# A change to a kernel

A Trainium2 kernel in raw Bass. Each change is traced through the code before it is run; then its result is given, and at the end why.

## The inputs

From the reference program:

~~~python
kernel_name = 'mk_early_fusion_embed_d1_tok_img512_r4_985651'
~~~

The reference program's inputs, by name, type and shape:

~~~text
x: float32 [4, 512, 64, 2]
x_txt: int32 [4, 77]
mask_BS_f1_0: float32 [4, 77]
L0_tok_w1: float32 [64, 8]
L0_tok_w2: float32 [64, 8]
L0_tok_w3: float32 [64, 64]
L0_tok_w4: float32 [64, 8]
L0_tok_w5: float32 [64, 8]
L0_tok_w6: float32 [64, 64]
L0_tok_w7: float32 [64, 8]
L0_tok_w8: float32 [64, 8]
L0_tok_w9: float32 [64, 64]
L0_tok_w10: float32 [64, 8]
L0_tok_w11: float32 [64, 8]
L0_tok_w12: float32 [64, 64]
L0_tok_alpha: float32 [1]
L0_tok_gamma: float32 [1]
L0_txt_item_emb: float32 [100001, 128]
L0_txt_pos_emb: float32 [200, 128]
L0_txt_Wq: float32 [4, 128, 128]
L0_txt_bq: float32 [4, 128]
L0_txt_Wk: float32 [4, 128, 128]
L0_txt_bk: float32 [4, 128]
L0_txt_Wv: float32 [4, 128, 128]
L0_txt_bv: float32 [4, 128]
L0_txt_Wo: float32 [4, 128, 128]
L0_txt_bo: float32 [4, 128]
L0_txt_ln1_g: float32 [4, 128]
L0_txt_ln1_b: float32 [4, 128]
L0_txt_ln2_g: float32 [4, 128]
L0_txt_ln2_b: float32 [4, 128]
L0_txt_W1: float32 [4, 128, 512]
L0_txt_b1: float32 [4, 512]
L0_txt_W2: float32 [4, 512, 128]
L0_txt_b2: float32 [4, 128]
L0_txt_lnf_g: float32 [128]
L0_txt_lnf_b: float32 [128]
L0_attn_W_q: float32 [128, 128]
L0_attn_W_k: float32 [128, 128]
L0_attn_W_v: float32 [512, 128]
L0_attn_W_out: float32 [128, 512]
L0_ffn_ln_g: float32 [128]
L0_ffn_ln_b: float32 [128]
L0_ffn_Wq: float32 [128, 128]
L0_ffn_Wk: float32 [128, 128]
L0_ffn_Wv: float32 [128, 128]
L0_ffn_Wo: float32 [128, 128]
L0_ffn_qn_g: float32 [64]
L0_ffn_kn_g: float32 [64]
L0_ffn_gate_W: float32 [128, 8]
L0_ffn_gate_b: float32 [8]
L0_ffn_W1: float32 [8, 128, 512]
L0_ffn_b1: float32 [8, 512]
L0_ffn_W2: float32 [8, 512, 128]
L0_ffn_b2: float32 [8, 128]
~~~

## The kernel

This version passes the check below. Parts that the changes do not touch are left out, as marked.

~~~python
from contextlib import ExitStack
import concourse.bass as bass
from concourse import mybir
F32 = mybir.dt.float32
F32R = mybir.dt.float32r
BF16 = mybir.dt.bfloat16
I32 = mybir.dt.int32
U32 = mybir.dt.uint32
ALU = mybir.AluOpType
ACT = mybir.ActivationFunctionType
AX = mybir.AxisListType
P = 128
BATCH, TOK, CH = 4, 512, 64
TXT = 77
D = 2 * CH
TT = TOK // P
TILES = TT + 1
T = TOK + TXT
ROWS = [P] * TT + [TXT]
NEG = -1.0e30
DQ = CH // 8
UNITS = 4 * TT
LAYERS, HEADS, HD, FF = 4, 8, 16, 512
SEQ4 = BATCH * TXT
KT = FF // P
LH, LD, LV = 8, 16, 64
# ... lines 27 to 32 left out
TILES_ALL = BATCH * TILES
# ... lines 34 to 43 left out
def fusion_kernel(nc, A, out):
    ctx = ExitStack()
    with ctx:
# ... lines 47 to 50 left out
        TP = TILES * P
# ... lines 52 to 67 left out
        hmask = sb("hmask", [P, HEADS])
# ... lines 69 to 77 left out
        rs_l = sb("rs_l", [P, TILES_ALL])
        nb_l = sb("nb_l", [P, TILES_ALL])
# ... lines 80 to 88 left out
        sT = sb("sT", [P, 2, TP])
# ... lines 90 to 93 left out
        ones = sb("ones", [P, T])
# ... lines 95 to 121 left out
        q_high = sb1("q_high", [P, TOK], F32R)
        k_high = sb1("k_high", [P, TOK], F32R)
        w_tv = sb1("w_tv", [P, 4 * CH])
        xT = sb1("xT", [P, TOK])
        qT = sb1("qT", [P, TOK], F32R)
        kT = sb1("kT", [P, TOK], F32R)
        v_tok = sb1("v_tok", [P, TT, 4 * CH])
        prob = sb1("prob", [P, 2, TOK])
        probT = sb1("probT", [P, 2, TOK])
# ... lines 131 to 167 left out
        gact = sb1("gact", [P, KT, SEQ4])
        w1_raw = sb1("w1_raw", [P, 2, EF])
        first_half.close()
        y_all = sb("y_all", [P, POS])
        y_h = sb("y_h", [P, POS], F32R)
        y_l = sb("y_l", [P, POS], F32R)
        linear_part = ExitStack()
        def sb2(name, shape, dt=F32):
# ... lines 176 to 182 stand in the diff
        lktok = sb2("lktok", [P, 2, TT, P])
        lden = sb2("lden", [P, 2, TILES, LH])
        lrexp = sb2("lrexp", [P, 2, TILES, LH, LD])
        lqbd = sb2("lqbd", [P, 2, 2, P])
        la = sb2("la", [P, 2, LH, P])
        lo = sb2("lo", [P, 2, 4, P])
        lsbd = sb2("lsbd", [P, 2, LH * LV])
        linear_part.close()
# ... lines 191 to 196 left out
        BANK_LQ, BANK_LTXT, BANK_LK, BANK_LV = 0, 1, 2, 3
        COL_LK, COL_LQ = P, 2 * P
# ... lines 199 to 204 left out
        fq = sb3("fq", [P, 2, FH, T])
        fk = sb3("fk", [P, 2, T])
        fp = sb3("fp", [P, 2, T])
        fpn = sb3("fpn", [P, 2, T])
# ... lines 209 to 212 left out
        foT = sb3("foT", [P, 2, T])
        attention_part.close()
        hid = sb("hid", [P, 4, TOK])
        hid_h = sb("hid_h", [P, 2, EK, TOK], F32R)
        hid_l = sb("hid_l", [P, 2, EK, TOK], F32R)
        gated = sb("gated", [P, 2, TOK])
        acc = sb("acc", [P, TOK])
# ... lines 220 to 223 left out
        ps = ctx.enter_context(nc.psum_tensor("ps", [P, 8, 512], F32))
        psf = ps[:, :, :].rearrange("p b n -> p (b n)")
        def banks(first, width, rows_=P):
            return psf[0:rows_, first * 512:first * 512 + width]
        S = {}
        for n in ("""const_pool x_loaded qk_weights qk_repeated qk_high params txt_ids txt_embed params_later setup_psum setup_done
# ... lines 230 to 236 left out
                  stat_tok rstd_lin stat_h rstd_h
# ... lines 238 to 259 left out
        def nth(turn, per_turn, k):
            return turn * per_turn + k
        def add_bias(pool, rows_, l):
            pool.tensor_tensor(tx_res[:, :, :], tx[:, :, :],
                               rows_[:, bass.ds(l, 1), :].broadcast_to([TXT, BATCH, D]), ALU.add).then_inc(S["tx_resid"], 1)
        @block.sync
        def _(sp):
# ... lines 267 to 278 left out
            def param(dst, src):
                sp.dma_start(dst, src).then_inc(S["params"], 16)
# ... lines 281 to 288 left out
            def later(dst, src):
                sp.dma_start(dst, src).then_inc(S["params_later"], 16)
# ... lines 291 to 295 left out
            def layer_weights(l, first=False):
                for dst, src, loaded, used, per in (
# ... lines 298 to 309 left out
                    sp.dma_start(dst, s).then_inc(S[loaded], 16)
# ... lines 311 to 321 left out
            def load(signal, dst, src):
                sp.dma_start(dst, src).then_inc(S[signal], 16)
# ... lines 324 to 349 left out
            def spread_gates(c, first=False):
                for e in range(E):
                    if not first:
                        sp.wait_ge(S["acc_used"], nth(c, E, e + 1 - E))
                    sp.dma_start(gate_b[:, e, :], gimg_rows[e:e + 1, bass.ds(c * TOK, TOK)].partition_broadcast(P)).then_inc(gate_in[e], 16)
            def store_chunk(b):
                sp.wait_ge(S["chunk_done"], nth(b, 1, 1))
                sp.dma_start(out[bass.ds(b, 1), 0:TOK, :].rearrange("a (t p) c -> p (a t) c", p=P), seq[:, bass.ds(b * TILES, TT), :]).then_inc(S["stored"], 16)
# ... lines 358 to 366 left out
            for b, r0, tile_, p0, n in TXT_PIECES:
                sp.dma_start(out[b, TOK + r0:TOK + r0 + n, :], txt_acc[p0:p0 + n, tile_, :]).then_inc(S["stored"], 16)
            sp.wait_ge(S["stored"], 16 * (BATCH + len(TXT_PIECES)))
        @block.gpsimd
        def _(pool):
# ... lines 372 to 402 left out
            pool.memset(ones[:, :], 1.0)
            pool.memset(causal01[:, :], 1.0)
            pool.memset(sT[:, :, :], 0.0)
# ... lines 406 to 414 left out
            pool.affine_select(out=hmask[:, :], in_=hmask[:, :], compare_op=ALU.is_ge, fill=0.0,
                               base=0, pattern=[[-HD, HEADS]], channel_multiplier=1)
            pool.drain()
            pool.affine_select(out=hmask[:, :], in_=hmask[:, :], compare_op=ALU.is_gt, fill=0.0,
                               base=HD, pattern=[[HD, HEADS]], channel_multiplier=-1)
            pool.drain().then_inc(S["const_pool"], 1)
            def rstd_txt(turn, k):
                pool.wait_ge(S["tx_stat"], nth(turn, 2, k))
                pool.tensor_tensor(tx_ve[:, :], tx_mv[:, :, 1], eps[0:TXT, 0:BATCH], ALU.add)
                pool.drain()
                pool.tensor_tensor(tx_rs[:, :], tx_ve[:, :], neghalf[0:TXT, 0:BATCH], ALU.pow).then_inc(S["tx_rstd"], 1)
            def deviations(tiles, n):
                pool.tensor_tensor(va_l[:, tiles], mv_l[:, tiles, 1], eps[:, 0:n], ALU.add)
                pool.tensor_tensor(nb_l[:, tiles], mv_l[:, tiles, 0], minus[:, 0:n], ALU.mult)
                pool.drain()
                pool.tensor_tensor(rs_l[:, tiles], va_l[:, tiles], neghalf[:, 0:n], ALU.pow)
                pool.drain()
                pool.tensor_tensor(nb_l[:, tiles], nb_l[:, tiles], rs_l[:, tiles], ALU.mult).then_inc(S["rstd_lin"], 1)
# ... lines 433 to 441 left out
                pool.tensor_tensor(w1_l[:, experts, :], w1_raw[:, :, :], w1_h[:, experts, :].bitcast(F32), ALU.subtract).then_inc(S["e_split"], 1)
                pool.wait_ge(S["stat_tok"], nth(l, 1, 1))
                tiles = bass.ds(l * TILES, TT)
                deviations(tiles, TT)
                rstd_txt(l, 3)
            pool.wait_ge(S["stat_tok"], BATCH + 1)
            deviations(slice(TT, TILES_ALL, TILES), BATCH)
            with pool.Fori(0, PAIRS) as p:
# ... lines 450 to 458 stand in the diff
                pool.wait_ge(S["stat_h"], nth(p, 1, 1))
                tiles = bass.ds(p * 2 * TILES, 2 * TILES)
                pool.tensor_tensor(va_f[:, tiles], mv_f[:, tiles, 1], eps[:, 0:2 * TILES], ALU.add)
                pool.drain()
                pool.tensor_tensor(rs_f[:, tiles], va_f[:, tiles], neghalf[:, 0:2 * TILES], ALU.pow)
                pool.drain()
                pool.tensor_tensor(vb_f[:, tiles], rs_f[:, tiles], rs_f[:, tiles], ALU.mult)
                pool.drain()
                pool.tensor_tensor(vb_f[:, tiles], vb_f[:, tiles], mv_f[:, tiles, 1], ALU.mult)
                pool.drain()
                pool.tensor_tensor(vb_f[:, tiles], vb_f[:, tiles], eps[:, 0:2 * TILES], ALU.add)
# ... lines 470 to 472 left out
                pool.tensor_tensor(rs_f[:, tiles], rs_f[:, tiles], va_f[:, tiles], ALU.mult)
                pool.tensor_tensor(nb_f[:, tiles], mv_f[:, tiles, 0], minus[:, 0:2 * TILES], ALU.mult)
                pool.drain()
                pool.tensor_tensor(nb_f[:, tiles], nb_f[:, tiles], rs_f[:, tiles], ALU.mult).then_inc(S["rstd_h"], 1)
            pool.wait_ge(S["block_params"], 16 * (6 + E))
            with pool.Fori(0, PAIRS) as p:
                for g, (t0, t1) in enumerate(CHUNKS):
                    for s in range(2):
                        pool.wait_ge(S["fa_ss"], nth(p, 2 * TILES, 2 * (t1 - 1) + s + 1))
                        pool.tensor_tensor(ss[:, s, t0:t1, :], ss[:, s, t0:t1, :], tiny[:, 0:4 * (t1 - t0)].rearrange("p (t h) -> p t h", h=4), ALU.add)
# ... lines 483 to 488 left out
                for s in range(2):
                    pool.wait_ge(S["y_high"], nth(p, 2, s + 1))
                    for cols in (bass.ds((2 * p + s) * TOK, TOK), bass.ds(BATCH * TOK + (2 * p + s) * TXT, TXT)):
                        op = pool.tensor_tensor(y_l[:, cols], y_all[:, cols], y_h[:, cols].bitcast(F32), ALU.subtract)
                    op.then_inc(S["y_split"], 1)
        @block.tensor
        def _(pe):
            def transpose(dst, src, rows_in):
                return pe.transpose(dst, src, ident[0:rows_in, 0:rows_in])
# ... lines 498 to 502 left out
            def tok_project_qk(b):
                pe.wait_ge(S["xT_ready"], nth(b, 1, 1))
                for k, bank in enumerate((BANK_Q, BANK_K)):
                    pe.matmul(ps[:, bank, :], w_qk[:, k, :, :].rearrange("p a r -> p (a r)"), xT[:, :], start=True, stop=True).then_inc(S["proj_full"], 1)
# ... lines 507 to 670 left out
            def turn_tiles(s, tiles):
                for i in tiles:
                    r = ROWS[i]
                    c0 = 4 * s * 512 + i * P
                    mm = transpose(psf[:, c0:c0 + r], xn[0:r, s, i, :], r)
                return mm
            BO, BS, BA = 0, 2, 4
            PAIR_ROWS = P // 4
            def la_scores(p, s, i):
                r = ROWS[i]
# ... lines 681 to 683 left out
                for g in range(4):
                    rows_ = slice(g * PAIR_ROWS, (g + 1) * PAIR_ROWS)
                    mm = pe.matmul(ps[0:r, BA + g, 0:2 * r], lk[rows_, s, i * P:i * P + r],
                                   lqbd[rows_, s, :, 0:r], start=True, stop=True)
                mm.then_inc(S["la_at"], 1)
            def la_outputs(p, s, i):
                r = ROWS[i]
                bank = BO + s
                if i >= 1:
                    pe.wait_ge(S["la_sbd"], nth(p, 2 * TT, 2 * (i - 1) + s + 1))
                    pe.wait_ge(S["seq_tile"], nth(p, 2 * TILES, 2 * (i - 1) + s + 1))
                    for g in range(4):
                        pe.matmul(ps[:, bank, g * r:(g + 1) * r], lsbd[:, s, g * P:(g + 1) * P], lq[:, s, i * P:i * P + r],
                                  start=(g == 0), stop=False, skip_group_check=True)
                pe.wait_ge(S["la_masked"], nth(p, 2 * TILES, 2 * i + s + 1))
                for h in range(LH):
                    p0, g = LV * (h % 2), h // 2
                    mm = pe.matmul(ps[p0:p0 + LV, bank, g * r:(g + 1) * r], lv[0:r, s, i, h * LV:(h + 1) * LV],
                                   la[0:r, s, h, 0:r], start=(i == 0 and h < 2), stop=True, skip_group_check=True)
                mm.then_inc(S["la_ot"], 1)
            def la_state(p, s, i):
                if i >= 1:
                    pe.wait_ge(S["la_sbd"], nth(p, 2 * TT, 2 * (i - 1) + s + 1))
                for g in range(4):
                    rows_ = slice(g * PAIR_ROWS, (g + 1) * PAIR_ROWS)
                    mm = pe.matmul(ps[rows_, BS + s, 0:2 * LV], lktok[:, s, i, rows_], lv[:, s, i, 2 * g * LV:2 * (g + 1) * LV],
                                   start=(i == 0), stop=(i == TT - 1), skip_group_check=True)
                mm.then_inc(S["la_state"], 1)
            def la_project(p, s, i):
                r = ROWS[i]
# ... lines 714 to 717 left out
                mm.then_inc(S["la_y"], 1)
            with pe.Fori(0, PAIRS) as p:
                for s in range(2):
                    pe.wait_ge(S["lin_free"], nth(p, 2, s + 1))
                    pe.wait_ge(S["la_norm"], nth(p, 4, s + 1))
                    turn_tiles(s, range(TT)).then_inc(S["la_normT"], 1)
                w_query, w_key = w_lT[:, 0:P], w_lT[:, P:2 * P]
                for s in range(2):
# ... lines 726 to 765 stand in the diff
                        for s in range(2):
                            la_project(p, s, i - 1)
                    la_scores(p, 1, i)
                    for s in range(2):
                        la_outputs(p, s, i)
                        if i < TT:
                            la_state(p, s, i)
                for s in range(2):
# ... lines 774 to 777 left out
            def fa_scores(p, n):
                i, h, s = units[n]
                r, width = ROWS[i], min((i + 1) * P, T)
# ... lines 781 to 787 left out
                c0 = 4 * s * 512 + i * P
                pe.matmul(psf[0:r, c0:c0 + r], identb[0:r, 0:r], causalb[0:r, 0:r],
# ... lines 790 to 792 left out
            def fa_turn(p, n):
                i, h, s = units[n]
                r = ROWS[i]
# ... lines 796 to 798 left out
                for j in range(i + 1):
                    c = ROWS[j]
                    mm = transpose(ps[0:c, 4 * s + 2, j * r:(j + 1) * r], fpn[0:r, s, j * P:j * P + c], r)
                mm.then_inc(S["fa_pt"], 1)
            def fa_values(p, n):
                i, h, s = units[n]
                r = ROWS[i]
# ... lines 806 to 809 left out
                for j in range(i + 1):
                    c = ROWS[j]
# ... lines 812 to 815 left out
            with pe.Fori(0, PAIRS) as p:
                for s in range(2):
                    pe.wait_ge(S["y_done"], nth(p, 2, s + 1))
                    pe.wait_ge(S["fa_xn"], nth(p, 2, s + 1))
                    turn_tiles(s, range(TILES)).then_inc(S["fa_xT"], 1)
# ... lines 821 to 828 left out
                for g, (t0, t1) in enumerate(CHUNKS):
                    for s in range(2):
                        pe.wait_ge(S["fa_norm"], nth(p, 4, 2 * g + s + 1))
                        for part in range(2):
                            for i in range(t0, t1):
                                r = ROWS[i]
                                c0 = (4 * s + 2 * part) * 512 + i * P
# ... lines 836 to 900 left out
        def _(dve):
# ... lines 902 to 909 left out
            def tok_queries_keys(b):
                for k, (dst, high, bank, ready) in enumerate(((qT, q_high, BANK_Q, "q_ready"), (kT, k_high, BANK_K, "k_ready"))):
                    dve.wait_ge(S["qk_high"], nth(b, 2, k + 1))
                    dve.scalar_tensor_tensor(dst[:, :], high[:, :].bitcast(F32), low_rows[:, k:k + 1], ps[:, bank, :],
                                             ALU.mult, ALU.add).then_inc(S[ready], 1)
# ... lines 915 to 920 left out
            def tok_out(b, n):
# ... lines 922 to 925 left out
                if a % 2 == 0:
                    dve.tensor_scalar(intra[:, s, :], o, rsum[:, n:n + 1], mix[:, s:s + 1], ALU.mult, ALU.mult).then_inc(S["out_done"], 1)
                else:
                    dst = seq[:, bass.ds(b * TILES + i, 1), s * CH:(s + 1) * CH]
                    dve.scalar_tensor_tensor(dst, o.unsqueeze(1), rsum[:, n:n + 1], intra[:, s, :].unsqueeze(1), ALU.mult, ALU.add).then_inc(S["out_done"], 1)
# ... lines 931 to 942 left out
            def scale_turned(l, k, g, c):
                dve.wait_ge(S["tx_normT"], nth(l, 2, k))
                dve.tensor_scalar(hT[:, :], ps[:, BANK_TX, 0:SEQ4], vcol[:, bass.ds(VEC[g] + l, 1)], vcol[:, bass.ds(VEC[c] + l, 1)],
                                  ALU.mult, ALU.add).then_inc(S["tx_hT"], 1)
            def txt_kbd(l, b):
                dve.scalar_tensor_tensor(
# ... lines 949 to 951 left out
                    hmask[:, :].unsqueeze(2).broadcast_to([P, HEADS, TXT]), ALU.add, ALU.mult).then_inc(S["tx_kbd"], 1)
# ... lines 953 to 959 left out
            def txt_shift(l, b):
# ... lines 961 to 964 left out
                dve.tensor_tensor(ts[:, b, :].rearrange("p (g h t) -> p g h t", g=2, h=HEADS // 2), scores,
                                  tnm[:, b, :].rearrange("p (g h) -> p g h", g=2).unsqueeze(3).broadcast_to([TXT, 2, HEADS // 2, TXT]),
                                  ALU.add).then_inc(S["tx_shift"], 1)
            def txt_context(l, b):
# ... lines 969 to 972 left out
                dve.tensor_tensor(tctx[:, b, :].rearrange("p (h d) -> p h d", h=HEADS), o[:, :, 0:HD],
                                  trs[:, b, :].unsqueeze(2).broadcast_to([TXT, HEADS, HD]), ALU.mult).then_inc(S["tx_ctx"], 1)
# ... lines 975 to 1029 left out
            dve.tensor_reduce(low_rows[:, :], low_sel[:, :, :], AX.X, ALU.add)
            dve.wait_ge(S["qk_weights"], 16 * 12)
            for part in range(3):
                cols = slice(part * DQ, (part + 1) * DQ)
                dve.tensor_scalar(w_qk[:, 0, :, cols], w_qk_in[:, 0, :, :], DQ ** -0.5, None, ALU.mult)
                dve.tensor_copy(w_qk[:, 1, :, cols], w_qk_in[:, 1, :, :])
# ... lines 1036 to 1039 left out
            dve.tensor_reduce(hpair[:, :], hmask[:, :].rearrange("p (g j) -> p j g", j=2), AX.X, ALU.add)
            dve.wait_ge(S["setup_psum"], 1)
            dve.tensor_copy(vcol[:, :], ps[:, 7, 0:NVEC[0]])
            dve.tensor_scalar(padrow[:, :, :], padrow[:, :, :], 0.0, NEG, ALU.is_equal, ALU.mult)
            dve.drain()
            dve.tensor_tensor(tmask[:, :, :], padrow[:, :, :], causal_t[:, :].unsqueeze(1).broadcast_to([TXT, BATCH, TXT]), ALU.add)
            dve.tensor_scalar(bq4[:, :], vcol[:, VEC["bq"]:VEC["bq"] + LAYERS], HD ** -0.5, None, ALU.mult)
            dve.wait_ge(S["txt_embed"], 16 * BATCH)
            dve.tensor_tensor(tx[:, :, :], tx[:, :, :], pos[:, :].unsqueeze(1).broadcast_to([TXT, BATCH, D]), ALU.add)
# ... lines 1049 to 1054 left out
            dve.drain()
            dve.tensor_tensor(tx_n[:, :, :], tx_n[:, :, :], lnf_g[:, :].unsqueeze(1).broadcast_to([TXT, BATCH, D]), ALU.mult)
            dve.drain()
            dve.tensor_tensor(seq[0:TXT, TT::TILES, :], tx_n[:, :, :], lnf_b[:, :].unsqueeze(1).broadcast_to([TXT, BATCH, D]), ALU.add)
            dve.drain()
            for b in range(BATCH):
                dve.bn_stats(st5[:, 0, b, :], seq[:, b * TILES + TT, :])
            dve.drain()
# ... lines 1063 to 1097 stand in the diff
                dve.tensor_tensor(la[0:r, s, :, 0:r].rearrange("p (g h) t -> p g h t", g=4),
                                  ps[0:r, 4:8, 0:2 * r].rearrange("p g (h t) -> p g h t", h=2),
                                  causal01[0:r, 0:r].unsqueeze(1).unsqueeze(1).broadcast_to([r, 4, 2, r]),
                                  ALU.mult).then_inc(S["la_masked"], 1)
            def la_keep_state(p, s, i):
                dve.wait_ge(S["la_state"], nth(p, 2 * TT, 2 * i + s + 1))
                dve.tensor_tensor(lsbd[:, s, :].rearrange("p (g h v) -> p g h v", g=4, h=2),
                                  ps[:, 2 + s, 0:2 * LV].rearrange("p (h v) -> p h v", h=2).unsqueeze(1).broadcast_to([P, 4, 2, LV]),
                                  hmask[:, :].rearrange("p (g h) -> p g h", g=4).unsqueeze(3).broadcast_to([P, 4, 2, LV]), ALU.mult).then_inc(S["la_sbd"], 1)
            def la_residual(p, s, i):
                r = ROWS[i]
                dve.wait_ge(S["la_y"], nth(p, 2 * TILES, 2 * i + s + 1))
# ... lines 1110 to 1124 stand in the diff
                        for s in range(2):
                            la_residual(p, s, i - 1)
                    la_mask(p, 1, i)
                    if i < TT:
                        for s in range(2):
                            la_keep_state(p, s, i)
                    if i >= 1:
                        dve.drain()
# ... lines 1133 to 1149 left out
            for h in range(FH):
                rows_ = slice(h * FD, (h + 1) * FD)
                dve.scalar_tensor_tensor(qkg[rows_, h:h + 1], vcol_f[rows_, VEC["qn"]:VEC["qn"] + 1], FD ** 0.5,
                                         vcol_f[rows_, VEC["kn"]:VEC["kn"] + 1], ALU.mult, ALU.mult)
            dve.drain()
            units = [(i, h, s) for i in TILE_ORDER for h in range(FH) for s in range(2)]
            def rowmax(p, n):
                i, h, s = units[n]
                r, width = ROWS[i], min((i + 1) * P, T)
                dve.wait_ge(S["fa_s"], nth(p, FU, n + 1))
                dve.tensor_reduce(fnm[0:r, n:n + 1], banks(4 * s, width, r), AX.X, ALU.max, negate=True).then_inc(S["fa_max"], 1)
            def scale(p, n):
                i, h, s = units[n]
                r, width = ROWS[i], min((i + 1) * P, T)
                dve.wait_ge(S["fa_exp"], nth(p, FU, n + 1))
                dve.reciprocal(frs[0:r, n:n + 1], fsum[0:r, n:n + 1])
# ... lines 1166 to 1168 left out
                dve.tensor_scalar(fpn[0:r, s, 0:width], fp[0:r, s, 0:width], frs[0:r, n:n + 1], None, ALU.mult).then_inc(S["fa_pn"], 1)
            def copy_pT(p, n):
                i, h, s = units[n]
                r = ROWS[i]
# ... lines 1173 to 1180 left out
            with dve.Fori(0, PAIRS) as p:
                for s in range(2):
                    dve.wait_ge(S["fa_xT"], nth(p, 2, s + 1))
                    dve.tensor_scalar(sT[:, s, 0:T], banks(4 * s, T), vcol_f[:, VEC["fg"]:VEC["fg"] + 1],
                                      vcol_f[:, VEC["fc"]:VEC["fc"] + 1], ALU.mult, ALU.add).then_inc(S["fa_hT"], 1)
                def lengths(i):
# ... lines 1187 to 1190 left out
                    for s in range(2):
                        dve.tensor_reduce(ss[:, s, i, :], sq[:, s, i, :].rearrange("p (h d) -> p h d", d=FD), AX.X, ALU.add).then_inc(S["fa_ss"], 1)
                for i in range(TILES):
                    lengths(i)
                for g, (t0, t1) in enumerate(CHUNKS):
                    for s in range(2):
                        dve.wait_ge(S["fa_rs"], nth(p, 4, 2 * g + s + 1))
                        qk4 = qkv[:, s, t0:t1, 0:2 * D].rearrange("p t (h d) -> p t h d", d=FD)
                        dve.tensor_tensor(qk4, qk4, ssr[:, s, t0:t1, :].unsqueeze(3).broadcast_to([P, t1 - t0, 2 * FH, FD]), ALU.mult).then_inc(S["fa_norm"], 1)
                for s in range(2):
                    dve.wait_ge(S["fa_T"], nth(p, 4, 2 * s + 1))
                    for h in range(FH):
                        dve.tensor_scalar(fq[:, s, h, :], banks(4 * s, T), qkg[:, h:h + 1], None, ALU.mult).then_inc(S["fa_qT"], 1)
# ... lines 1204 to 1224 left out
            dve.tensor_tensor(lg[:, :, :], lg[:, :, :], lgm[:, :].unsqueeze(2).broadcast_to([P, GT, E]), ALU.add).then_inc(S["g_shift"], 1)
# ... lines 1226 to 1247 left out
            def experts(c, rows, first=False):
# ... lines 1249 to 1259 left out
                def gated_product(e):
                    dve.wait_ge(gate_in[e], nth(c, 16, 16))
                    dve.wait_ge(S["down"], nth(c, E, e + 1))
                    dst = acc[:, 0:width] if e == 0 else gated[:, e % 2, 0:width]
                    dve.scalar_tensor_tensor(dst, ps[:, 4 + (e + 1) % 2, 0:width], vcol_f[:, VEC["b2"] + e:VEC["b2"] + e + 1],
                                             gate_b[:, e, 0:width], ALU.add, ALU.mult).then_inc(S["acc_used"], 1)
# ... lines 1266 to 1296 left out
        def _(act):
# ... lines 1298 to 1303 left out
            def tok_probT(b, n):
                act.wait_ge(S["probT_full"], nth(b, UNITS, n + 1))
                act.activation(probT[:, n % 2, :], ps[:, BANK_T, :], ACT.Copy).then_inc(S["probT_ready"], 1)
# ... lines 1307 to 1309 left out
            def txt_pT(l, b, g):
                act.wait_ge(S["tx_pt"], nth(l, 2 * BATCH, 2 * b + g + 1))
                act.activation(tpT[:, b, g * HALF:(g + 1) * HALF], ps[0:TXT, BANK_TPT, 0:HALF], ACT.Copy).then_inc(S["tx_pT"], 1)
# ... lines 1313 to 1317 left out
            def tok_xT(b):
                act.wait_ge(S["proj_full"], nth(b, 5, 1))
                act.activation(xT[:, :], ps[:, BANK_XT, :], ACT.Copy).then_inc(S["xT_ready"], 1)
            def tok_high(b):
                for k, (high, bank) in enumerate(((q_high, BANK_Q), (k_high, BANK_K))):
                    act.wait_ge(S["proj_full"], nth(b, 5, k + 2))
                    act.activation(high[:, :], ps[:, bank, :], ACT.Copy).then_inc(S["qk_high"], 1)
            def first_loop_turn(t, last=False):
                act.wait_ge(S["proj_full"], nth(t, 5, 4))
                act.activation(v_tok[:, 0:2, :], ps[:, BANK_V, :], ACT.Copy).then_inc(S["va_ready"], 1)
                act.wait_ge(S["proj_full"], nth(t, 5, 5))
                act.activation(v_tok[:, 2:4, :], ps[:, BANK_V + 1, :], ACT.Copy).then_inc(S["vb_ready"], 1)
                for n in range(UNITS + 2):
# ... lines 1331 to 1337 left out
                    if n == AT_CTX_TURN:
                        act.wait_ge(S["tx_ct"], nth(t, 1, 1))
                        act.activation(cT[:, :], ps[:, BANK_TX, 0:SEQ4], ACT.Copy).then_inc(S["tx_cT"], 1)
# ... lines 1341 to 1359 left out
            act.activation(w_lT[:, :], banks(0, 6 * P), ACT.Copy)
            act.activation(vcol_f[:, :], ps[:, 3, 0:NVEC[1]], ACT.Copy)
            act.activation(w_loT[:, :, :], ps[:, 2, :].rearrange("p (g n) -> p g n", g=4), ACT.Copy)
            act.drain().then_inc(S["l_wT_done"], 1)
            def normalise5(p, s, tiles, rs, nb, done):
                for i in tiles:
                    k = (2 * p + s) * TILES + i
                    op = act.activation(xn[:, s, i, :], seq[:, bass.ds(k, 1), :].rearrange("p a d -> p (a d)"), ACT.Identity,
                                        bias=nb[:, bass.ds(k, 1)], scale=rs[:, bass.ds(k, 1)])
                op.then_inc(S[done], 1)
            with act.Fori(0, PAIRS) as p:
                act.wait_ge(S["rstd_lin"], BATCH)
                for s in range(2):
                    normalise5(p, s, range(TT), rs_l, nb_l, "la_norm")
                for s in range(2):
                    act.wait_ge(S["la_normT"], nth(p, 4, s + 1))
                    act.activation(sT[:, s, 0:TOK], ps[:, 4 * s, :], ACT.Copy).then_inc(S["la_hT"], 1)
                def exps(s, text):
                    cols = slice(TOK, T) if text else slice(0, TOK)
                    for k, part in enumerate((lt1, lt2)):
                        act.wait_ge(S["la_min"], nth(p, 8, 4 * text + 2 * s + k + 1))
                        act.activation(part[:, s, cols], part[:, s, cols], ACT.Exp).then_inc(S["la_exp"], 1)
                def values(i):
# ... lines 1383 to 1406 stand in the diff
                        act.wait_ge(S["la_ot"], nth(p, 2 * TILES, 2 * i + s + 1))
                        act.activation(lo[:, s, :, 0:r], ps[:, s, 0:4 * r].rearrange("p (g t) -> p g t", g=4), ACT.Copy).then_inc(S["la_lo"], 1)
            act.sem_inc(S["y_done"], 2)
            units = [(i, h, s) for i in TILE_ORDER for h in range(FH) for s in range(2)]
            def exp(p, n):
                i, h, s = units[n]
                r, width = ROWS[i], min((i + 1) * P, T)
                act.wait_ge(S["fa_max"], nth(p, FU, n + 1))
                if n >= 2:
                    act.wait_ge(S["fa_pn"], nth(p, FU, n - 1))
                act.activation(fp[0:r, s, 0:width], banks(4 * s, width, r), ACT.Exp, bias=fnm[0:r, n:n + 1],
                               accum_out=fsum[0:r, n:n + 1]).then_inc(S["fa_exp"], 1)
            def copy_pT(p, n):
                i, h, s = units[n]
                r = ROWS[i]
# ... lines 1422 to 1424 left out
                if i < TT:
                    act.activation(fpT[:, s, 0:(i + 1) * r], ps[:, 4 * s + 2, 0:(i + 1) * r], ACT.Copy).then_inc(S["fa_pT_act"], 1)
                else:
                    act.activation(fpT[:, s, 0:TT * r], ps[:, 4 * s + 2, 0:TT * r], ACT.Copy)
                    act.activation(fpT[0:r, s, TT * r:(TT + 1) * r], ps[0:r, 4 * s + 2, TT * r:(TT + 1) * r], ACT.Copy).then_inc(S["fa_pT_act"], 1)
            def copy_oT(p, n):
                i, h, s = units[n]
                if h == FH - 1:
                    r = ROWS[i]
                    act.wait_ge(S["fa_o"], nth(p, FU, n + 1))
                    for k in range(FH):
                        rows_ = slice(k * FD, (k + 1) * FD)
                        op = act.activation(foT[rows_, s, i * P:i * P + r], ps[rows_, 4 * s + 3, k * P:k * P + r], ACT.Copy)
                    op.then_inc(S["fa_oT"], 1)
            with act.Fori(0, PAIRS) as p:
                act.wait_ge(S["rstd_h"], nth(p, 1, 1))
                for s in range(2):
                    normalise5(p, s, range(TILES), rs_f, nb_f, "fa_xn")
                for i in range(TILES):
                    for s in range(2):
                        act.wait_ge(S["fa_qkv"], nth(p, 2 * TILES, 2 * i + s + 1))
                        act.activation(qkv[:, s, i, :], ps[:, 4 * s + 2 + i % 2, 0:3 * D], ACT.Copy).then_inc(S["fa_qkv_sb"], 1)
                for s in range(2):
                    act.wait_ge(S["fa_T"], nth(p, 4, 2 * s + 2))
                    act.activation(fk[:, s, :], banks(4 * s + 2, T), ACT.Copy).then_inc(S["fa_kT"], 1)
# ... lines 1450 to 1456 left out
                for s in range(2):
                    act.wait_ge(S["y_ps"], nth(p, 2, s + 1))
                    act.activation(y_all[:, bass.ds((2 * p + s) * TOK, TOK)], ps[:, 4 * s, :], ACT.Copy)
                    act.activation(y_all[:, bass.ds(BATCH * TOK + (2 * p + s) * TXT, TXT)], ps[:, 4 * s + 1, 0:TXT], ACT.Copy).then_inc(S["y_done"], 1)
# ... lines 1461 to 1493 left out
~~~

## The check

Each version is built for the chip and then run in the instruction-level simulator with its race detector on. The run must end, and the outputs must be finite and agree with the reference within bounds. A version can fail by a data race, a semaphore race, a deadlock, NaN or inf, wrong values, a read of memory that it has not written, or a refusal by the build. The simulator fills memory that was never written with NaN and refuses most reads of bytes that still belong to an earlier tile. The race detector takes semaphore waits and drains, with what follows from them, as order. Queue order serves between TensorE's matmuls and transposes, except in the row-tile case below; on another engine it does not order a compute instruction's write after an earlier compute instruction's read, whatever the distance. It also counts as data races, when nothing orders them, two engines on one PSUM bank and 32-partition quadrant, reads included; two matmuls from different row tiles of one tiling mode into one bank and quadrant; and two Pool instructions in which different Q7 cores both read or both write the same 16 partitions, the cores being counted from each operand's start partition. A wait on an engine's compute instruction covers its earlier compute instructions. Most reads of SBUF or PSUM bytes last written under another tensor's name are refused, padding included.

## Change 1, to the kernel above

~~~diff
--- before.py
+++ after.py
@@ -176,7 +176,8 @@
             return linear_part.enter_context(nc.sbuf_tensor(name, shape, dt))
         lt1 = sb2("lt1", [P, 2, T])
         lt2 = sb2("lt2", [P, 2, T])
-        lz = sb2("lz", [P, 2, TP])
+        lz = sb2("lz", [P, 2, T])
+        lqz = sb2("lqz", [P, 2, T])
         lq = sb2("lq", [P, 2, T])
         lk = sb2("lk", [P, 2, T])
         lv = sb2("lv", [P, 2, TILES, LH * LV])
@@ -450,9 +451,11 @@
                 for i in range(TILES):
                     for s in range(2):
                         if i == 0:
-                            pool.wait_ge(S["la_q"], nth(p, 2, s + 1))
+                            pool.wait_ge(S["la_q"], nth(p, 3, s + 1))
                         else:
                             pool.wait_ge(S["la_at"], nth(p, 2 * TILES, 2 * i + s - 1))
+                        if i == TT:
+                            pool.wait_ge(S["la_q"], nth(p, 3, 3))
                         r = ROWS[i]
                         pool.tensor_tensor(lqbd[:, s, :, 0:r], lq[:, s, i * P:i * P + r].unsqueeze(1).broadcast_to([P, 2, r]),
                                            hpair[:, :].unsqueeze(2).broadcast_to([P, 2, r]), ALU.mult).then_inc(S["la_qbd"], 1)
@@ -726,40 +729,64 @@
                     pe.wait_ge(S["la_hT"], nth(p, 4, s + 1))
                     for w, bank in ((w_key, BANK_LK), (w_query, BANK_LQ)):
                         pe.matmul(ps[:, 4 * s + bank, :], w, sT[:, s, 0:TOK], start=True, stop=True).then_inc(S["la_qk"], 1)
-                for i in range(TILES):
+                for s in range(2):
+                    pe.wait_ge(S["la_norm"], nth(p, 4, s + 3))
+                    turn_tiles(s, [TT]).then_inc(S["la_normT"], 1)
+                def values(i):
                     for s in range(2):
                         if i >= 1:
                             pe.wait_ge(S["la_vdone"], nth(p, 2 * TILES, 2 * (i - 1) + s + 1))
                         pe.matmul(ps[:, 4 * s + BANK_LV, :], sT[:, s, i * P:(i + 1) * P], w_lT[:, 2 * P:6 * P], start=True, stop=True).then_inc(S["la_vfull"], 1)
-                    if i == 1:
-                        for s in range(2):
-                            pe.wait_ge(S["la_norm"], nth(p, 4, s + 3))
-                            turn_tiles(s, [TT]).then_inc(S["la_normT"], 1)
-                    if i == 3:
-                        for s in range(2):
-                            pe.wait_ge(S["la_hT"], nth(p, 4, s + 3))
-                            for w, col in ((w_key, COL_LK), (w_query, COL_LQ)):
-                                pe.matmul(ps[:, 4 * s + BANK_LTXT, col:col + TXT], w, sT[:, s, TOK:T], start=True, stop=True).then_inc(S["la_qk"], 1)
-                for s in range(2):
-                    pe.wait_ge(S["la_feat"], nth(p, 8, 2 * s + 2))
+                def turn_keys(s):
+                    pe.wait_ge(S["la_feat"], nth(p, 8, 2 * s + 1))
                     for i in range(TT):
                         mm = transpose(ps[:, 4 * s + BANK_LK, i * P:(i + 1) * P], lk[:, s, i * P:(i + 1) * P], P)
                     mm.then_inc(S["la_ktps"], 1)
-                for s in range(2):
-                    pe.wait_ge(S["la_qz"], nth(p, 2, s + 1))
-                    for i in range(TILES):
-                        mm = pe.matmul(ps[:, 4 * s + BANK_LQ, i * LH:(i + 1) * LH], lz[:, s, i * P:(i + 1) * P], hmask[:, :], start=True, stop=True)
+                def denominators(s):
+                    pe.wait_ge(S["la_qz"], nth(p, 3, s + 1))
+                    for i in range(TT):
+                        mm = pe.matmul(ps[:, BANK_LQ + s, i * LH:(i + 1) * LH], lqz[:, s, i * P:(i + 1) * P], hmask[:, :], start=True, stop=True)
                     mm.then_inc(S["la_den"], 1)
+                def denominators_text():
+                    pe.wait_ge(S["la_qz"], nth(p, 3, 3))
+                    for s in range(2):
+                        mm = pe.matmul(ps[0:TXT, BANK_LK, s * LH:(s + 1) * LH], lqz[:, s, TOK:T], hmask[:, :], start=True, stop=True)
+                    mm.then_inc(S["la_den"], 1)
+                def spread(dst, s, i):
+                    r = ROWS[i]
+                    return transpose(dst, lrexp[0:r, s, i, :, :].rearrange("p h d -> p (h d)"), r)
+                def spread_image(s):
+                    pe.wait_ge(S["la_rden"], nth(p, 3, s + 1))
+                    for i in range(TT):
+                        mm = spread(ps[:, BANK_LQ + s, i * P:(i + 1) * P], s, i)
+                    mm.then_inc(S["la_rT"], 1)
+                def spread_text():
+                    pe.wait_ge(S["la_rden"], nth(p, 3, 3))
+                    for s in range(2):
+                        mm = spread(ps[:, BANK_LK, (1 + s) * P:(1 + s) * P + TXT], s, TT)
+                    mm.then_inc(S["la_rT"], 1)
+                values(0)
+                for s in range(2):
+                    pe.wait_ge(S["la_hT"], nth(p, 4, s + 3))
+                    for w, col in ((w_key, COL_LK), (w_query, COL_LQ)):
+                        pe.matmul(ps[:, 4 * s + BANK_LTXT, col:col + TXT], w, sT[:, s, TOK:T], start=True, stop=True).then_inc(S["la_qk"], 1)
+                turn_keys(0)
+                values(1)
+                values(2)
+                denominators(0)
+                turn_keys(1)
+                values(3)
+                spread_image(0)
+                pe.wait_ge(S["la_feat"], nth(p, 8, 6))
+                denominators(1)
+                values(4)
+                spread_image(1)
+                pe.wait_ge(S["la_ktok"], nth(p, 2, 1))
+                denominators_text()
+                spread_text()
                 pe.wait_ge(S["la_vdone"], nth(p, 2 * TILES, 2 * TILES))
-                for s in range(2):
-                    pe.wait_ge(S["la_rden"], nth(p, 2, s + 1))
-                    pe.wait_ge(S["la_ktok"], nth(p, 2, s + 1))
-                    for i in range(TILES):
-                        r = ROWS[i]
-                        c0 = (4 * s + 2) * 512 + i * P
-                        mm = transpose(psf[:, c0:c0 + r], lrexp[0:r, s, i, :, :].rearrange("p h d -> p (h d)"), r)
-                    mm.then_inc(S["la_rT"], 1)
-                pe.wait_ge(S["la_q"], nth(p, 2, 2))
+                pe.wait_ge(S["la_ktok"], nth(p, 2, 2))
+                pe.wait_ge(S["la_feat"], nth(p, 8, 8))
                 for i in range(TILES):
                     la_scores(p, 0, i)
                     if i >= 1:
@@ -1063,35 +1090,51 @@
             for b in range(BATCH):
                 op = dve.bn_aggr(mv_l[:, b * TILES + TT, :], st5[:, 0, b, :])
             op.then_inc(S["stat_tok"], 1)
-            dve.memset(lz[:, :, T:TP], 0.0)
-            def la_features(p, s, text):
-                k0 = 4 * text + 2 * s
-                cols = slice(TOK, T) if text else slice(0, TOK)
+            def la_cols(text):
+                return slice(TOK, T) if text else slice(0, TOK)
+            def la_source(s, text, k):
                 if text:
-                    src = [ps[:, 4 * s + BANK_LTXT, c:c + TXT] for c in (COL_LK, COL_LQ)]
-                else:
-                    src = [ps[:, 4 * s + bank, :] for bank in (BANK_LK, BANK_LQ)]
-                for k, part in enumerate((lt1, lt2)):
-                    dve.wait_ge(S["la_qk"], nth(p, 8, k0 + (2 if text else k + 1)))
-                    dve.tensor_scalar(part[:, s, cols], src[k], 0.0, None, ALU.min).then_inc(S["la_min"], 1)
-                for k, (part, feat) in enumerate(((lt1, lk), (lt2, lq))):
-                    dve.wait_ge(S["la_exp"], nth(p, 8, k0 + k + 1))
-                    dve.scalar_tensor_tensor(feat[:, s, cols], src[k], 0.0, part[:, s, cols], ALU.max, ALU.add).then_inc(S["la_feat"], 1)
-            def la_running(p):
-                dve.drain()
-                for s in range(2):
-                    dve.tensor_tensor_scan(lz[:, s, 0:T], ones[:, :], lk[:, s, :], 0.0, ALU.mult, ALU.add)
-                dve.drain()
-                for s in range(2):
-                    dve.tensor_tensor(lz[:, s, 0:T], lz[:, s, 0:T], lq[:, s, :], ALU.mult).then_inc(S["la_qz"], 1)
+                    c = (COL_LK, COL_LQ)[k]
+                    return ps[:, 4 * s + BANK_LTXT, c:c + TXT]
+                return ps[:, 4 * s + (BANK_LK, BANK_LQ)[k], :]
+            def la_below(p, s, text, k):
+                dve.wait_ge(S["la_qk"], nth(p, 8, 4 * text + 2 * s + (2 if text else k + 1)))
+                part = (lt1, lt2)[k]
+                dve.tensor_scalar(part[:, s, la_cols(text)], la_source(s, text, k), 0.0, None, ALU.min).then_inc(S["la_min"], 1)
+            def la_feature(p, s, text, k):
+                part, feat = ((lt1, lk), (lt2, lq))[k]
+                dve.wait_ge(S["la_exp"], nth(p, 8, 4 * text + 2 * s + k + 1))
+                dve.scalar_tensor_tensor(feat[:, s, la_cols(text)], la_source(s, text, k), 0.0, part[:, s, la_cols(text)],
+                                         ALU.max, ALU.add).then_inc(S["la_feat"], 1)
+            def la_running(s, text):
+                cols = la_cols(text)
+                dve.tensor_tensor_scan(lz[:, s, cols], ones[:, cols], lk[:, s, cols], lz[:, s, TOK - 1:TOK] if text else 0.0, ALU.mult, ALU.add)
+            def la_key_sums(s, text):
+                cols = la_cols(text)
+                return dve.tensor_tensor(lqz[:, s, cols], lz[:, s, cols], lq[:, s, cols], ALU.mult)
             def la_reciprocal(p, s):
-                dve.wait_ge(S["la_den"], nth(p, 2, s + 1))
-                den = lden[:, s, :, :]
-                dve.tensor_scalar(den, ps[:, 4 * s + BANK_LQ, 0:TILES * LH].rearrange("p (t h) -> p t h", h=LH), 1e-6, None, ALU.max)
+                dve.wait_ge(S["la_den"], nth(p, 3, s + 1))
+                den = lden[:, s, 0:TT, :]
+                dve.tensor_scalar(den, ps[:, BANK_LQ + s, 0:TT * LH].rearrange("p (t h) -> p t h", h=LH), 1e-6, None, ALU.max)
                 dve.drain()
                 dve.reciprocal(den, den)
                 dve.drain()
-                dve.tensor_copy(lrexp[:, s, :, :, :], den.unsqueeze(3).broadcast_to([P, TILES, LH, LD])).then_inc(S["la_rden"], 1)
+                dve.tensor_copy(lrexp[:, s, 0:TT, :, :], den.unsqueeze(3).broadcast_to([P, TT, LH, LD])).then_inc(S["la_rden"], 1)
+            def la_reciprocal_text(p):
+                dve.wait_ge(S["la_den"], nth(p, 3, 3))
+                den = lden[0:TXT, :, TT, :]
+                dve.tensor_scalar(den, ps[0:TXT, BANK_LK, 0:2 * LH].rearrange("p (s h) -> p s h", h=LH), 1e-6, None, ALU.max)
+                dve.drain()
+                dve.reciprocal(den, den)
+                dve.drain()
+                dve.tensor_copy(lrexp[0:TXT, :, TT, :, :], den.unsqueeze(3).broadcast_to([TXT, 2, LH, LD])).then_inc(S["la_rden"], 1)
+            def la_divide(p, s):
+                dve.wait_ge(S["la_rT"], nth(p, 3, s + 1))
+                dve.tensor_tensor(lq[:, s, 0:TOK], ps[:, BANK_LQ + s, :], lq[:, s, 0:TOK], ALU.mult).then_inc(S["la_q"], 1)
+            def la_divide_text(p):
+                dve.wait_ge(S["la_rT"], nth(p, 3, 3))
+                dve.tensor_tensor(lq[:, :, TOK:T], ps[:, BANK_LK, P:3 * P].rearrange("p (s t) -> p s t", s=2)[:, :, 0:TXT], lq[:, :, TOK:T],
+                                  ALU.mult).then_inc(S["la_q"], 1)
             def la_mask(p, s, i):
                 r = ROWS[i]
                 dve.wait_ge(S["la_at"], nth(p, 2 * TILES, 2 * i + s + 1))
@@ -1110,15 +1153,36 @@
                 at_ = seq[0:r, bass.ds((2 * p + s) * TILES + i, 1), :]
                 dve.tensor_tensor(at_, ps[0:r, s, 0:D].unsqueeze(1), at_, ALU.add).then_inc(S["seq_tile"], 1)
             with dve.Fori(0, PAIRS) as p:
-                for text in (0, 1):
-                    for s in range(2):
-                        la_features(p, s, text)
-                la_running(p)
-                for s in range(2):
-                    la_reciprocal(p, s)
-                for s in range(2):
-                    dve.wait_ge(S["la_rT"], nth(p, 2, s + 1))
-                    dve.tensor_tensor(lq[:, s, :], banks(4 * s + 2, T), lq[:, s, :], ALU.mult).then_inc(S["la_q"], 1)
+                la_below(p, 0, 0, 0)
+                la_below(p, 0, 0, 1)
+                la_feature(p, 0, 0, 0)
+                la_below(p, 1, 0, 0)
+                la_feature(p, 0, 0, 1)
+                la_running(0, 0)
+                la_below(p, 1, 0, 1)
+                la_feature(p, 1, 0, 0)
+                dve.drain()
+                la_key_sums(0, 0).then_inc(S["la_qz"], 1)
+                la_feature(p, 1, 0, 1)
+                la_running(1, 0)
+                for s in range(2):
+                    for k in range(2):
+                        la_below(p, s, 1, k)
+                la_reciprocal(p, 0)
+                la_key_sums(1, 0).then_inc(S["la_qz"], 1)
+                for s in range(2):
+                    for k in range(2):
+                        la_feature(p, s, 1, k)
+                dve.drain()
+                la_divide(p, 0)
+                for s in range(2):
+                    la_running(s, 1)
+                la_reciprocal(p, 1)
+                la_key_sums(0, 1)
+                la_key_sums(1, 1).then_inc(S["la_qz"], 1)
+                la_divide(p, 1)
+                la_reciprocal_text(p)
+                la_divide_text(p)
                 for i in range(TILES):
                     la_mask(p, 0, i)
                     if i >= 1:
@@ -1383,24 +1447,26 @@
                     for s in range(2):
                         act.wait_ge(S["la_vfull"], nth(p, 2 * TILES, 2 * i + s + 1))
                         act.activation(lv[:, s, i, :], ps[:, 4 * s + BANK_LV, :], ACT.Copy).then_inc(S["la_vdone"], 1)
+                def keys(s):
+                    act.wait_ge(S["la_ktps"], nth(p, 2, s + 1))
+                    act.activation(lktok[:, s, :, :], ps[:, 4 * s + BANK_LK, :].rearrange("p (t d) -> p t d", t=TT), ACT.Copy).then_inc(S["la_ktok"], 1)
+                act.wait_ge(S["rstd_lin"], BATCH + 1)
+                for s in range(2):
+                    normalise5(p, s, [TT], rs_l, nb_l, "la_norm")
                 exps(0, 0)
-                values(0)
-                exps(1, 0)
-                values(1)
-                act.wait_ge(S["rstd_lin"], BATCH + 1)
-                for s in range(2):
-                    normalise5(p, s, [TT], rs_l, nb_l, "la_norm")
                 for s in range(2):
                     act.wait_ge(S["la_normT"], nth(p, 4, s + 3))
                     act.activation(sT[:, s, TOK:T], ps[:, 4 * s + BANK_LTXT, 0:TXT], ACT.Copy).then_inc(S["la_hT"], 1)
-                values(2)
-                values(3)
+                exps(1, 0)
+                values(0)
+                values(1)
                 exps(0, 1)
                 exps(1, 1)
+                keys(0)
+                values(2)
+                keys(1)
+                values(3)
                 values(4)
-                for s in range(2):
-                    act.wait_ge(S["la_ktps"], nth(p, 2, s + 1))
-                    act.activation(lktok[:, s, :, :], ps[:, 4 * s + BANK_LK, :].rearrange("p (t d) -> p t d", t=TT), ACT.Copy).then_inc(S["la_ktok"], 1)
                 for i in range(TILES):
                     for s in range(2):
                         r = ROWS[i]
~~~

### Trace

**1. Diff by hunk.**
- SBUF: `lz` shrinks from `[P, 2, TP]` to `[P, 2, T]`, and `lqz` `[P, 2, T]` is new.
- Pool: `la_q` goes from 2 to 3 per turn, with an added wait at `i == TT`.
- PE: the text turn moves ahead of `values(0)`, followed by `turn_keys`, `denominators`, `spread_image` and the text forms. Stream 1's denominators move from bank 4 to `BANK_LQ + s` = 1, and the text ones use bank 2. `la_qz`, `la_den`, `la_rden` and `la_rT` count 3 per turn.
- DVE: the `lz` padding memset goes. The helpers are split into below, feature, running, key_sums, reciprocal and divide, and a hand-made order replaces the loops.
- ACT: `keys(s)` is new, and text normalising and copies are reordered.

**2. Operands and space.** `lz` was 2*640*4 = 5120 B. `lz` plus `lqz` are 9424 B, so growth is 4304 B per partition. The total cannot be formed because many allocations are left out. The padding is no longer read: `lqz[:, s, TOK:T]` is 77 columns wide, giving output `ps[0:TXT, BANK_LK, ...]`. `lrexp` and `lden` text rows stop at 77, and `spread` reads `lrexp[0:r, ...]` with r = 77. The scan's initial value `lz[:, s, 511:512]` is a [P, 1] scalar written by the image scan. `la_divide_text` has one PSUM input, at columns 128..204 and 256..332, exactly what `spread_text` writes.

**3. Counts, turn 0.** `la_q`: `la_divide` twice and `la_divide_text` once, so 3. `la_qz`: `la_key_sums(0, 0)`, `(1, 0)` and one on `(1, 1)`, so 3. `la_den`: 1, 2, 3 from PE. `la_rden` and `la_rT` likewise. `la_feat` stays at 8, in order s0 k0, s0 k1, s1 k0, s1 k1, then text s0 twice and s1 twice. `turn_keys(1)` waits for 3, which is s1 k0, the key feature. In turn 1 the bases are 3 and 8, matching `nth(p, 3, ...)` and `nth(p, 8, ...)`.

**4. Does any wait cycle arise?** ACT issues `exps(0,0)` (`la_min` 1, 2), the text copies (`la_normT` 3, 4), `exps(1,0)` (`la_min` 3, 4), then `values(0)`. DVE reaches `la_below(p, 1, 0, 1)` without anything from later PE work. PE `values(2)` needs `la_vdone` 3 and 4, given by ACT `values(1)`. `denominators(0)` needs `la_qz` 1, and DVE has the four text belows issued before `la_reciprocal(p, 0)`, so ACT's text exps and then `keys(0)` proceed. PE `values(3)` needs `la_vdone` 5 and 6, after `keys(0)`, whose `la_ktps` 1 came earlier. `values(4)` needs ACT `values(3)` after `keys(1)`, whose `la_ktps` 2 precedes `values(3)` on PE. `spread_image(1)` needs `la_rden` 2, which follows `la_den` 2 from `denominators(1)`. The text chain ends with `la_rT` 3. Every wait has a producer ahead of it.

**5. Bank 1, taken by stream 1 while it is stream 0's text bank.** Could PE write it while DVE still reads text there? `pe.wait_ge(S["la_feat"], nth(p, 8, 6))` precedes `denominators(1)`, and increment 6 is stream 0's second text feature, the last DVE read of bank 1. ACT's earlier read is covered by `la_hT` 3 before the text matmuls. Closed.

**6. Other banks.** Bank 0: `la_qz` 1 follows s0 k1, which read bank 0's queries, before `denominators(0)`; `la_rden` 1 follows the DVE read before `spread_image(0)`. Bank 2: `la_ktok` 1 releases ACT's read before `denominators_text`, and `la_rden` 3 precedes `spread_text`. Scores write banks 4 to 7: `la_feat` 8 covers 4 and 5, `la_ktok` 2 covers 6, and the last `la_vdone` covers 7. The removed `la_q` 2 wait protected banks 0 to 2: `la_outputs` and then `la_state` now come after `la_masked`, and DVE's `la_mask` follows every divide.

**7. Pool's earlier start.** `lqbd` for stream 0 is written after `la_q` 1. Could PE still read last turn's copy? `la_q` 1 follows `la_rT` 1, from a PE transpose behind the earlier score matmuls, and the Trainium skill's TensorE page has matmuls complete in program order. Text columns of `lq` wait for `la_q` 3.

**8. DVE dependencies on DVE, by hand.** The order is below(0,k0), below(0,k1), feature(0,k0), below(1,k0), feature(0,k1), `la_running(0, 0)`. Feature(0,k0) writes `lk[:, 0, 0:512]`; the scan reads exactly those bytes. The former `la_running` began with `dve.drain()`; the new one has none, and none stands earlier in the turn's sequence.

Do intervening waits order it? below(1,k0) waits for `la_qk` 3, a PE projection issued before any feature wait. feature(0,k1) waits for `la_exp` 2; ACT needs only `la_min` 2, incremented before feature(0,k0). The only early observer of `la_feat` 1 is PE's `turn_keys(0)`, and nothing from it returns to DVE before the scan. So no wait or drain covers this read after write.

**9. Does distance rescue it?** Two DVE instructions lie between. The Trainium skill's Vector page measures that the `DRAIN` after every DVE op does not make a same-engine read after write safe, yet that one intervening op removed the stale read on silicon. The check's race detector, however, counts waits and drains as order and grants queue order only to TensorE in so many words. Its remark on other engines names a write after a read, which leaves some doubt about this direction.

**10. The remaining DVE pairs.** `la_key_sums(0, 0)` reads `lz` after a drain. `la_running(1, 0)` reads the `lk` that feature(1,k0) wrote before that drain. `la_key_sums(1, 0)` has the drains inside `la_reciprocal(p, 0)`. The text scans follow the drain after the text features, and the text key sums follow `la_reciprocal(p, 1)`. In-place divides come after drained reads. Only `la_running(0, 0)` lacks an ordering event.

**11. Weighing.** Banks, counts and progress close. What stays open is the image scan of stream 0 reading `lk` with neither drain nor covering wait, present on every turn. The likelier forecast is a reported data race at that scan. If the detector accepts intervening instructions for a read after a write, the version would pass.

Verdict before the run: it fails with a data race (chance of passing: 42 in 100).

### Result

The version failed with a data race.

~~~text
RaceCondition: Single-core race (core 0)
READ(lk) without proper synchronization with prior op WRITE(lk) which is DVE instruction #488, but this READ is only synchronized with DVE instructions through #487.
Prior Instruction I-3966 : DVE TensorScalarPtr wait:S[la_exp]>=R[DVE_tmp_3957] out=[dt.float32@lk_set:[[1178, 128], [1, 512]]] in=[dt.float32@ps_set+1024:[[4096, 128], [1, 512]], 0, dt.float32@lt1_set:[[1178, 128], [1, 512]]] op0=AluOpType.max reverse0=False op1=AluOpType.add reverse1=False apply_transpose=False is_tensor_scalar_addr=False is_scalar_tensor_tensor=True is_tensor_tensor_scan=False negate_second_output=False  update:S[la_feat]++1
Current Instruction I-3973 : DVE TensorScalarPtr out=[dt.float32@lz_set:[[1178, 128], [1, 512]]] in=[dt.float32@ones_set:[[589, 128], [1, 512]], 0, dt.float32@lk_set:[[1178, 128], [1, 512]]] op0=AluOpType.mult reverse0=False op1=AluOpType.add reverse1=False apply_transpose=False is_tensor_scalar_addr=False is_scalar_tensor_tensor=True is_tensor_tensor_scan=True negate_second_output=False 
~~~

## Trying a fix

Step 8 found this fault. The prior write, DVE instruction #488, is `la_feature(p, 0, 0, 0)` into `lk`. The current read is the scan in `la_running(0, 0)`, ordered only through #487. The repair must supply a covering wait or a DVE drain directly before that scan; step 10's other pairs already have one.

~~~diff
--- before.py
+++ after.py
@@ -1159,4 +1159,5 @@
                 la_below(p, 1, 0, 0)
                 la_feature(p, 0, 0, 1)
+                dve.drain()
                 la_running(0, 0)
                 la_below(p, 1, 0, 1)
~~~

The drain stands after both image features of stream 0, so the scan reads a finished `lk`. It waits on no other engine and changes no semaphore count or allocation, so it adds no cycle. A recount of the later scans, key sums and divides finds a drain before each dependent read. The remaining risk is a fault hidden behind the first, most likely the earlier use of bank 1 in turn 1, whose `lin_free` increments are left out. Passing is likelier. Chance of passing: 83 in 100.

The patched version passed the check.

The pass confirms the cure: the drain puts a real ordering event between `lk`'s write and its read, though the patched version was not run on a chip. It keeps the whole change. "directly before that scan" is too narrow: a drain before `la_feature(p, 0, 0, 1)` also lies between. The bank 1 risk was a guess at left-out `lin_free` lines; no such fault appeared.

## Why change 1 failed

The deciding rule is the check's: waits and drains are order, and queue order serves TensorE. The message shows it applied to a DVE read after write. Before the change, the `dve.drain()` that opened `la_running(p)` protected both scans; the rewrite lost it.

On a chip, not run. The Trainium skill's Vector page measured that a back-to-back read can be stale and that one intervening DVE op removes it. Two intervene here, so it points to a checker objection only, though its measured shapes differ.

The trace in hindsight. The forecast was right. Step 8 decided it, by finding the lost `dve.drain()` and no wait whose chain reaches the feature. Step 6 is right but incomplete on the removed `la_q` 2 wait: it covered DVE's earlier reads of banks 0 to 2, and also the old divides' reads of banks 3, 6 and 7 through `banks(4 * s + 2, T)`. The new divides read only banks 0 to 2, and for those the step's ordering by `la_masked` holds. The result settles step 9's doubt whether two intervening instructions satisfy the detector on a read after write: they do not. Step 10's claim that `la_running(1, 0)` was already drained is borne out: the patched version adds no drain there and passes.

To carry over. When a block of VectorE work that opened with a drain is split and interleaved by hand, check for each read that a drain, or a wait whose chain includes the writer or a later compute instruction of its engine, lies between the write and the read; intervening instructions do not satisfy this check.
